# A change to a kernel

A Trainium2 kernel in raw Bass for eight cores. Each change is traced through the code before it is run; then its result is given, and at the end why.

## The inputs

From the reference program:

~~~python
kernel_name = 'mk_decoder_postln_d2_seqx_r4_b2a90a'
~~~

The reference program's inputs, by name, type and shape, before any split over the cores:

~~~text
x: float32 [4, 512, 256]
ctx_1024: float32 [4, 64, 256]
mask_Bx1xSxS2_bf0: bool [4, 1, 512, 64]
L0_attn_W_qkv: float32 [256, 768]
L0_attn_b_qkv: float32 [768]
L0_attn_W_out: float32 [256, 256]
L0_attn_b_out: float32 [256]
L0_xattn_Wq: float32 [256, 256]
L0_xattn_bq: float32 [256]
L0_xattn_Wk: float32 [256, 256]
L0_xattn_bk: float32 [256]
L0_xattn_Wv: float32 [256, 256]
L0_xattn_bv: float32 [256]
L0_xattn_Wo: float32 [256, 256]
L0_xattn_bo: float32 [256]
L0_ffn_routing_W: float32 [8, 256]
L0_ffn_expert_bias: float32 [8]
L0_ffn_sW1: float32 [256, 128]
L0_ffn_sb1: float32 [128]
L0_ffn_sW2: float32 [128, 256]
L0_ffn_sb2: float32 [256]
L0_ffn_rW1: float32 [8, 256, 128]
L0_ffn_rb1: float32 [8, 128]
L0_ffn_rW2: float32 [8, 128, 256]
L0_ffn_rb2: float32 [8, 256]
L1_attn_W: float32 [768, 256]
L1_attn_b: float32 [768]
L1_xattn_q_w: float32 [256, 256]
L1_xattn_q_b: float32 [256]
L1_xattn_k_w: float32 [256, 256]
L1_xattn_k_b: float32 [256]
L1_xattn_v_w: float32 [256, 256]
L1_xattn_v_b: float32 [256]
L1_xattn_o_w: float32 [256, 256]
L1_xattn_o_b: float32 [256]
L1_ffn_w_router: float32 [256, 8]
L1_ffn_w1: float32 [8, 256, 512]
L1_ffn_w3: float32 [8, 256, 512]
L1_ffn_w2: float32 [8, 512, 256]
L1_ffn_sw1: float32 [256, 512]
L1_ffn_sw3: float32 [256, 512]
L1_ffn_sw2: float32 [512, 256]
~~~

## The kernel

This version passes the check below. Parts that the changes do not touch are left out, as marked.

~~~python
from contextlib import ExitStack
import concourse.bass as bass
from concourse import mybir
F32 = mybir.dt.float32
F32R = mybir.dt.float32r
BF16 = mybir.dt.bfloat16
U8 = mybir.dt.uint8
U32 = mybir.dt.uint32
ALU = mybir.AluOpType
ACT = mybir.ActivationFunctionType
AX = mybir.AxisListType
P = 128
CORES = 8
B, S, D = 4, 512, 256
NT, KC = S // P, D // P
H, DH = 16, 16
SK = 64
NE = 8
HID1 = 512
HB1 = HID1 // P
EPS = 1e-5
# ... lines 22 to 24 left out
HALF = S // 2
HN = HALF // P
# ... lines 27 to 35 left out
SCALE_X = float(DH) ** -0.5
GONE = -3e38
CH = HB1 * (NE + 1)
NR, N13, N2, NM = 6, 4, 3, 3
GATES_AT = 6
AHEAD, BEHIND = 3, 3
# ... lines 42 to 81 left out
HALF_EVENTS = {
# ... lines 83 to 92 left out
    "dve_masked": {"x_sm": 2 * HN, "e_u": NE + 1},
    "dve_shifted": {"x_sub": 2 * HN, "e_ev": NE + 2},
# ... lines 95 to 97 left out
HALF_DMAS = "x_in xt_in".split()
SEMS = """w_c w_c2 w_bc w_aq w_akv w_rows w_rows2 w_o w_b w_d ctx_in pen_in f0_in pen cast setup a_pad a_one a_bias dve_own0 dve_own1 dve_owna
a_tq a_tkv a_qr a_kr a_q2 a_kt a_k2 a_vt a_v a_s a_mx a_nt a_qm a_st a_ex a_keep a_pv a_ot a_sa a_sp a_sat
c_tp c_ct c_k c_v c_kb0 c_kc c_kb1 c_vb
d_s d_mx d_ex d_vn d_out ln3_ag ln3_ep ln3_rs ln3_done dve_own
# ... lines 103 to 109 stand in the diff
            return ctx.enter_context(nc.sbuf_tensor(name, shape, dt))
        W = sb("W", [P, W_ALL])
        BR = sb("BR", [P, R_ALL])
        BC = sb("BC", [P, C_ALL])
        K = sb("K", [P, K_ALL])
        b2 = sb("b2", [NE, D])
# ... lines 116 to 118 left out
        fbuf = sb("fbuf", [P, NE + 1, 512])
# ... lines 120 to 125 left out
        raw2 = fbuf[:].rearrange("p a b -> p (a b)")[:, NR * 512:NR * 768].rearrange("p (n b) -> p n b", b=D)
        w13h, w13l = sb("w13h", [P, N13, 512], F32R), sb("w13l", [P, N13, 512], F32R)
        w2h, w2l = sb("w2h", [P, N2, D], F32R), sb("w2l", [P, N2, D], F32R)
        hmh, hml = sb("hmh", [P, NM, HALF], F32R), sb("hml", [P, NM, HALF], F32R)
        XTh, XTl = sb("XTh", [P, KC, HALF], F32R), sb("XTl", [P, KC, HALF], F32R)
        def both(name, shape, dt=F32):
            return [sb(f"{name}{h}", shape, dt) for h in range(2)]
        X, XT = both("X", [P, HN, D]), both("XT", [P, KC, HALF])
# ... lines 134 to 145 left out
        v_d = otok
# ... lines 147 to 154 left out
        ex = [r[:].rearrange("p (j s) -> p j s", j=HN) for r in r_d]
        hsF = r_c[1][:, 0:2 * HALF].rearrange("p (n s) -> p n s", n=2)
        hmF = r_c[1][:, 2 * HALF:5 * HALF].rearrange("p (n s) -> p n s", n=NM)
# ... lines 158 to 165 left out
        stats, mv = both("stats", [P, HN, 6]), both("mv", [P, HN, 2])
        veps, rstd = both("veps", [P, HN]), both("rstd", [P, HN])
# ... lines 168 to 171 left out
        cmb, cmbT = both("cmb", [P, HN, NE]), both("cmbT", [NE, HALF])
# ... lines 173 to 176 left out
        psum = ctx.enter_context(nc.psum_tensor("psum", [P, 8, 512], F32))
        bank = [psum[:, i, :] for i in range(8)]
# ... lines 179 to 194 left out
        f_w13 = [ctx.enter_context(nc.semaphore(f"f_w13_{i}")) for i in range(NR)]
        f_w2 = [ctx.enter_context(nc.semaphore(f"f_w2_{i}")) for i in range(NR)]
# ... lines 197 to 203 left out
            return BR[:, a:b]
        def col(name):
            a, b = CO[name]
            return BC[:, a:b]
        def const(name):
# ... lines 209 to 214 stand in the diff
            def mark(self, instruction):
                self.n += 1
                instruction.then_inc(self.sem, 1)
            def wait(self):
                self.engine.wait_ge(self.sem, self.n)
        with nc.Block() as block:
            @block.sync
            def _(sp):
                def load_first(c):
                    if c >= NR:
                        sp.wait_ge(s["f_13l"], c - NR + 1)
                    sp.dma_start(raw13[:, c % NR], experts[c, :, 0:512]).then_inc(f_w13[c % NR], 16)
                def load_second(c):
                    if c >= NR:
                        sp.wait_ge(s["f_2l"], c - NR + 1)
                    sp.dma_start(raw2[:, c % NR], experts[c, :, 512:768]).then_inc(f_w2[c % NR], 16)
                def load_weights(first, end, done):
                    a, b = WO[first][0], WO[end][0] if end else W_ALL
                    sp.dma_start(W[:, a:b], weights[:, a:b]).then_inc(s[done], 16)
                for h in range(2):
                    sp.dma_start(XT[h][:], xt[:, h * HALF:(h + 1) * HALF].rearrange("(k p) s -> p k s", p=P))\
                        .then_inc(group[h]["xt_in"], 16)
                    if h == 0:
                        load_weights("a_q", "a_kv", "w_aq")
                        sp.dma_start(BC[:, :], cols).then_inc(s["w_bc"], 16)
                        sp.dma_start(K[:, 0:K_FIRST], consts[:, 0:K_FIRST]).then_inc(s["w_c"], 16)
                        load_weights("a_kv", "x0_k", "w_akv")
                sp.dma_start(K[:, K_FIRST:], consts[:, K_FIRST:]).then_inc(s["w_c2"], 16)
                early = RO["x0_v"][1]
                for h in range(2):
                    sp.dma_start(X[h][:], x[h * HALF:(h + 1) * HALF].rearrange("(t p) d -> p t d", p=P))\
                        .then_inc(group[h]["x_in"], 16)
                    if h == 0:
                        sp.dma_start(BR[:, 0:early], rows[0:early].partition_broadcast(P)).then_inc(s["w_rows"], 16)
                        sp.dma_start(ctok[:, :], ctx_in).then_inc(s["ctx_in"], 16)
                        load_weights("x0_k", "a_o", "w_b")
                load_weights("a_o", "d_q", "w_o")
                sp.dma_start(mask8[:], mask.rearrange("(t p) k -> p t k", p=P)).then_inc(s["pen_in"], 16)
                sp.dma_start(BR[:, early:], rows[early:].partition_broadcast(P)).then_inc(s["w_rows2"], 16)
                sp.dma_start(fbuf[:], f0).then_inc(s["f0_in"], 16)
                sp.dma_start(b2[:, :], b2rows).then_inc(s["f0_in"], 16)
                load_weights("d_q", None, "w_d")
                for h in range(2):
                    sp.wait_ge(*at(h, "e_y", NE + 1))
                for c in range(CH + AHEAD + 1):
                    if c < CH:
# ... lines 261 to 269 stand in the diff
                def feature_major(dst, wt, m0, rhs):
                    for k in range(KC):
                        last = mm(dst, wt[:, k, m0:m0 + P], rhs[:, k, :], start=(k == 0), stop=(k == KC - 1))
                    return last
                def token_major(dst, src, t, wt):
                    for k in range(KC):
                        last = mm(dst, src[:, k, t * P:(t + 1) * P], wt[:, k, :], start=(k == 0), stop=(k == KC - 1))
# ... lines 277 to 347 left out
                def hide_later(group_, i):
# ... lines 349 to 352 left out
                    mm(bank[n % RING][:, P * g:P * (g + 1)], identb[:], causalb[:], start=False, stop=True,
                       skip_group_check=True).then_inc(s["a_s"], 1)
# ... lines 355 to 368 left out
                def turn_maxima(t):
                    pe.wait_ge(s["a_mx"], HPT * NJ * (t + 1))
                    if t == 0:
                        pe.wait_ge(s["a_qr"], NT)
                    elif t >= 2:
                        pe.wait_ge(s["a_sat"], t - 1)
                    tr(bank[3][:, 0:P], nm[t % 2][:], ident).then_inc(s["a_nt"], 1)
                def shifted(t, kb_, i, fill_first=False):
# ... lines 377 to 381 left out
                    elif m == 0:
                        pe.wait_ge(s["a_v"], NT)
# ... lines 384 to 424 left out
                def half(h):
                    m_, g = M[h], group[h]
                    def turn(src, done):
# ... lines 428 to 430 left out
                        last.then_inc(g[done], 1)
# ... lines 432 to 452 left out
                    else:
                        pe.wait_ge(s["a_ot"], NT)
# ... lines 455 to 458 left out
                    for blk in range(KC):
                        if blk:
                            yield
                        feature_major(m_[blk][:, 0:HALF], w("x0_q"), blk * P, XT[h]).then_inc(g["x_q"], 1)
# ... lines 463 to 465 left out
                    for u in range(2 * HN):
                        t, k = divmod(u, 2)
                        for i in range(4):
                            last = mm(m_[i][:, u * P:(u + 1) * P], qT[h][32 * i:32 * i + 32, k, t * P:(t + 1) * P],
                                      kb[0][32 * i:32 * i + 32, k, 2 * i:2 * i + 2, :], start=(u == 0), stop=True,
                                      skip_group_check=True)
# ... lines 472 to 514 left out
                    for e in range(NE + 2):
                        if e <= NE:
# ... lines 517 to 522 left out
                            feature_major(m_[e % 2][:, 0:HALF], fbuf[:, e, 0:D].rearrange("p (k n) -> p k n", k=KC),
                                          0, XT[h]).then_inc(g["e_h"], 1)
# ... lines 525 to 541 left out
                    pe.wait_ge(*at(h, "e_ev", NE))
# ... lines 543 to 548 left out
                    pe.wait_ge(*at(h, "e_ev", NE + 2))
# ... lines 550 to 602 left out
                def keep_warm(n, spare=bank[3]):
                    for _ in range(n):
                        mm(spare[:, :], identb[:], causalb[:].unsqueeze(1).to_broadcast([P, 4, P]), start=True, stop=True)
                for j in range(NT):
# ... lines 607 to 612 left out
                    for o in range(2):
                        for k in range(KC):
                            last = mm(bank[j][:, o * HALF:(o + 1) * HALF], kT[h][:, k, t * P:(t + 1) * P], qT[o][:, k, :],
                                      start=(k == 0), stop=(k == KC - 1))
                    last.then_inc(s["d_s"], 1)
                keep_warm(3, bank[5])
                for j in range(NT):
                    h, tk = divmod(j, HN)
# ... lines 621 to 629 stand in the diff
                    last = tr(bank[5][:, k * P:k * P + QW], X[0][0:QW, 0, k * P:(k + 1) * P], ident[0:QW, 0:QW])
                last.then_inc(s["xt4_ps"], 1)
                pe.wait_ge(s["xt4_a"], 1)
                for n, name in enumerate(("x1_q", "x1_qs")):
                    for blk in range(KC):
                        for k in range(KC):
                            last = mm(bank[6][:, (2 * n + blk) * QW:(2 * n + blk + 1) * QW],
                                      w(name)[:, k, blk * P:(blk + 1) * P], XT[0][:, k, 0:QW],
                                      start=(k == 0), stop=(k == KC - 1))
                last.then_inc(s["w_q"], 1)
                mm(bank[7][:, :], identb[:], windowb[:].unsqueeze(1).to_broadcast([P, 8, SK]), start=True, stop=False)
# ... lines 641 to 645 left out
                keep_warm(12)
                pe.wait_ge(s["w_ex"], 1)
                for pr in range(4):
                    last = tr(bank[5][:, pr * P:(pr + 1) * P], pb[0][:, 0, pr * P:(pr + 1) * P], ident)
                last.then_inc(s["w_tp"], 1)
                pe.wait_ge(s["w_pt"], 1)
                for k in range(KC):
                    for pr in range(4):
                        to = (4 * k + pr) * 2 * (DH + 1)
# ... lines 655 to 661 stand in the diff
                last.then_inc(s["w_op"], 1)
                pe.wait_ge(s["w_oa"], 1)
                for k in range(KC):
                    last = mm(bank[5][0:QW, 0:D], OT[0][:, k, 0:QW], w("x1_o")[:, k, :], start=(k == 0), stop=(k == KC - 1))
# ... lines 666 to 689 stand in the diff
                    (lh, ll), (rh, rl) = lhs, rhs
                    mm(dst, lh, rh, start=start, stop=False, skip_group_check=True)
                    mm(dst, ll, rh, start=False, stop=False, skip_group_check=True)
                    return mm(dst, lh, rl, start=False, stop=stop, skip_group_check=True)
                for k in range(CH + BEHIND):
                    if k < CH:
                        pe.wait_ge(s["f_13l"], k + 1)
                        if k >= 4:
                            pe.wait_ge(s["f_m"], k - 3)
                        if k == 0:
                            last = first_chunk()
                        for n in range(2 if k else 0):
                            for kc in range(KC):
                                w_at = slice((2 * n + kc) * P, (2 * n + kc + 1) * P)
                                last = split(FH[k % 4][:, n * HALF:(n + 1) * HALF],
                                             (w13h[:, k % N13, w_at], w13l[:, k % N13, w_at]),
# ... lines 706 to 713 stand in the diff
                                          start=(kc == 0), stop=(kc == KC - 1))
                        last.then_inc(s["q_lg"], 1)
# ... lines 716 to 732 stand in the diff
                def key_side(t):
                    act.wait_ge(s["a_kt"], t + 1)
                    A(K2[t], KT[t], ACT.Identity, bias=const("kones"), scale=const("krows")).then_inc(s["a_k2"], 1)
                def value_side(t):
                    act.wait_ge(s["a_vt"], t + 1)
                    act.wait_ge(s["a_one"], NT)
                    A(V2[t][:, :, :, 0:DH].rearrange("p g i e -> p (g i) e"),
                      bank[4 + t][:, :].rearrange("p (n e) -> p n e", e=2 * DH)[:, :, DH:2 * DH], ACT.Copy)\
# ... lines 741 to 749 left out
                def turned_sums(t):
                    act.wait_ge(s["a_sp"], t + 1)
                    src = bank[5 if t == NT - 1 else 3][:, P:(KC + 1) * P].rearrange("p (k s) -> p k s", k=KC)
                    A(XT[t // HN][:, :, (t % HN) * P:(t % HN + 1) * P], src, ACT.Copy).then_inc(s["a_sat"], 1)
                def half(h):
                    m_, g = M[h], group[h]
                    def turned(dst, ps, done):
                        act.wait_ge(*at(h, ps))
                        A(dst[:, 0, :], m_[2][:, 0:HALF], ACT.Copy).then_inc(g[done], 1)
# ... lines 759 to 769 left out
                    for blk in range(KC):
# ... lines 771 to 773 left out
                        A(qT[h][:, blk, :], m_[blk][:, 0:HALF], ACT.Identity, bias=col("x0_q")[:, blk:blk + 1],
                          scale=SCALE_X).then_inc(g["x_qt"], 1)
                    for u in range(2 * HN + 1):
# ... lines 777 to 783 left out
                        if u >= 1:
# ... lines 785 to 789 left out
                            A(ptb[h][:, b_ % 2, :], m_[b_ % 2][:, :], ACT.Copy).then_inc(g["x_pt"], 1)
# ... lines 791 to 794 left out
                    for e in range(NE + 1):
# ... lines 796 to 802 left out
                        if e == 0:
                            yield
                            act.wait_ge(*at(h, "g_a"))
                            A(ga[h][:, 1], ga[h][:, 0], ACT.Exp).then_inc(g["g_e"], 1)
                            yield
                            act.wait_ge(*at(h, "g_b1"))
                            A(ga[h][:, 4], ga[h][:, 2], ACT.Ln).then_inc(g["g_l"], 1)
                    yield
                    turned(XT[h], "xt3_ps", "xt3_a")
                    for blk in range(KC):
                        yield
                        act.wait_ge(*at(h, "d_qk", KC))
                        A(qT[h][:, blk, :], m_[0][:, blk * HALF:(blk + 1) * HALF], ACT.Identity,
                          bias=col("d_q")[:, blk:blk + 1], scale=1.0 / D).then_inc(g["d_q"], 1)
# ... lines 817 to 832 left out
                def split_first(c):
                    act.wait_ge(f_w13[c % NR], 16 * (c // NR + 1))
                    if c >= N13:
                        act.wait_ge(s["f_h"], c - N13 + 1)
                    A(w13h[:, c % N13], raw13[:, c % NR], ACT.Copy).then_inc(s["f_13h"], 1)
                def split_second(c):
                    act.wait_ge(f_w2[c % NR], 16 * (c // NR + 1))
                    if c >= N2:
                        act.wait_ge(s["f_y"], c - N2 + 1)
                    A(w2h[:, c % N2], raw2[:, c % NR], ACT.Copy).then_inc(s["f_2h"], 1)
                for c in range(AHEAD):
                    split_first(c)
                for j in range(NT):
                    h, t = divmod(j, HN)
                    act.wait_ge(s["d_mx"], j + 1)
                    A(ex[h][:, t, :], bank[j][:, :], ACT.Exp, bias=nmax[0][:, j:j + 1],
                      accum_out=rsum[0][:, j:j + 1]).then_inc(s["d_ex"], 1)
                act.wait_ge(s["xt4_ps"], 1)
                A(XT[0][:, :, 0:QW], bank[5][:, 0:KC * P].rearrange("p (k q) -> p k q", k=KC)[:, :, 0:QW], ACT.Copy)\
                    .then_inc(s["xt4_a"], 1)
                act.wait_ge(s["w_sub"], 1)
# ... lines 854 to 871 stand in the diff
                        if c >= NM:
                            act.wait_ge(s["f_y"], c - NM + 1)
                        A(hmh[:, c % NM, :], hmF[:, c % NM, :], ACT.Copy).then_inc(s["f_hh"], 1)
                    if k == GATES_AT:
                        act.wait_ge(s["q_a"], 1)
# ... lines 877 to 884 stand in the diff
                nought = pool.to_reg(0.0)
                def query_side(t):
                    pool.wait_ge(s["a_qr"], t + 1)
                    pool.tensor_tensor(Q2[t], QR[t % 2], qside[:], ALU.add).then_inc(s["a_q2"], 1)
                def keys_and_values(t):
                    pool.wait_ge(s["a_kr"], t + 1)
                    pool.tensor_tensor(KT[t].rearrange("p (r c) -> p r c", c=H), KR[t % 2].rearrange("p (r c) -> p r c", c=H),
                                       col("a_kv").unsqueeze(1).to_broadcast([P, HT, H]), ALU.add).then_inc(s["a_kt"], 1)
# ... lines 893 to 898 left out
                def half(h):
                    g = group[h]
                    def rsqrt(st):
                        pool.wait_ge(*at(h, f"ln{st}_ag"))
                        pool.tensor_scalar(veps[h][:], mv[h][:, :, 1], EPS, None, ALU.add).then_inc(g[f"ln{st}_ep"], 1)
                        pool.wait_ge(*at(h, f"ln{st}_ep"))
                        pool.tensor_tensor(rstd[h][:], veps[h][:], expo[:, 0:HN], ALU.pow).then_inc(g[f"ln{st}_rs"], 1)
                    def add_bias(st, name):
                        if st:
                            pool.wait_ge(*at(h, f"xt{st}_ps"))
                        else:
                            pool.wait_ge(group[h]["x_in"], 16)
                        pool.wait_ge(s["w_rows2" if st else "w_rows"], 16)
                        pool.tensor_tensor(X[h][:], X[h][:], row(name).unsqueeze(1).to_broadcast([P, HN, D]), ALU.add)\
                            .then_inc(g[f"x_bias{st}"], 1)
# ... lines 914 to 920 left out
                    rsqrt(0)
# ... lines 922 to 924 left out
                    rsqrt(1)
                    yield
                    add_bias(2, "f0_o")
                    yield
                    pool.wait_ge(*at(h, "g_c"))
                    pool.tensor_tensor(ga[h][:, 6], ga[h][:, 5], expo[:, 4:5].unsqueeze(1).to_broadcast([P, HN, NE]),
# ... lines 931 to 941 stand in the diff
                pool.wait_ge(s["w_c"], 16)
                pool.tensor_tensor(qside[:].rearrange("p (g r c) -> p g r c", g=NJ, c=H),
                                   col("a_q").unsqueeze(1).unsqueeze(1).to_broadcast([P, NJ, TR, H]),
                                   const("qside").unsqueeze(2).unsqueeze(3).to_broadcast([P, NJ, TR, H]), ALU.add)\
                    .then_inc(s["a_bias"], 1)
                pool.wait_ge(s["a_bias"], 1)
                for t in range(NT):
# ... lines 949 to 953 left out
                interleave("pool", half)
                def rest_of_first(c):
                    pool.wait_ge(s["f_13h"], c + 1)
                    pool.tensor_tensor(w13l[:, c % N13], raw13[:, c % NR], w13h[:, c % N13].bitcast(F32), ALU.subtract)\
# ... lines 958 to 964 stand in the diff
                    .then_inc(s["x1_bias"], 1)
                def rest_of_second(c):
# ... lines 967 to 979 stand in the diff
                def statistics(h, own):
                    own.wait()
                    for t in range(HN):
                        own.mark(V.bn_stats(stats[h][:, t, :], X[h][:, t, :]))
                    own.wait()
                    for t in range(HN):
                        last = V.bn_aggr(mv[h][:, t, :], stats[h][:, t, :])
                    return last
                def normalise(h, t):
                    return V.tensor_scalar(X[h][:, t, :], X[h][:, t, :], mv[h][:, t, 0:1], rstd[h][:, t:t + 1],
                                           ALU.subtract, ALU.mult)
                def pick(h, own):
# ... lines 992 to 994 left out
                    own.wait()
# ... lines 996 to 998 left out
                    own.wait()
                    own.mark(V.tensor_copy(ixf[h][:], ix[h][:]))
                    yield
                    own.wait()
# ... lines 1003 to 1006 left out
                    own.wait()
                def context():
# ... lines 1009 to 1011 left out
                    V.tensor_scalar(pen[:], mask8[:], GONE, 10.0, ALU.mult, ALU.mult).then_inc(s["pen"], 1)
# ... lines 1013 to 1018 left out
                    for blk in range(KC):
                        V.scalar_tensor_tensor(kr[:, 0, blk], kbank(1, blk), col("x1_k")[:, blk:blk + 1], rk[:, 0:SK],
                                               ALU.add, ALU.mult).then_inc(s["c_kc"], 1)
                        V.scalar_tensor_tensor(kr[:, 1, blk], kbank(2, blk), col("x1_ks")[:, blk:blk + 1],
                                               rk[:, SK:2 * SK], ALU.add, ALU.mult).then_inc(s["c_kc"], 1)
# ... lines 1024 to 1029 left out
                    V.tensor_tensor(kr[:, 2], kr[:, 0], kr[:, 1], ALU.add).then_inc(s["c_kc"], 1)
                    v.wait_ge(s["c_kc"], 5)
                    for blk in range(KC):
                        yield
                        V.tensor_tensor(kb[1][:, blk], kr[:, 2, blk].unsqueeze(1).to_broadcast([P, 8, SK]), blkmask,
                                        ALU.mult).then_inc(s["c_kb1"], 1)
# ... lines 1036 to 1045 left out
                def prepare():
                    v.wait_ge(s["w_bc"], 16)
                    V.tensor_scalar_mul(col("x0_q"), col("x0_q"), SCALE_X).then_inc(s["cast"], 1)
                    V.tensor_scalar_mul(col("d_q"), col("d_q"), 1.0 / D).then_inc(s["cast"], 1)
# ... lines 1050 to 1085 left out
                def attended_out(t):
# ... lines 1087 to 1089 left out
                    attn_own.wait()
                    V.tensor_tensor(SA[t % 2][:].rearrange("p (c e) -> p c e", e=DH), OTM[t % 2][:, :, 0:DH],
                                    over.to_broadcast([P, H, DH]), ALU.mult).then_inc(s["a_sa"], 1)
                attn_own = Own(v, s["dve_owna"])
                def half(h):
                    m_, g = M[h], group[h]
                    own = Own(v, s[f"dve_own{h}"])
                    def turned(dst, ps, done):
                        v.wait_ge(*at(h, ps))
                        V.tensor_copy(dst[:, 1, :], m_[3][:, 0:HALF]).then_inc(g[done], 1)
                    def add_result(done, bias):
                        v.wait_ge(*at(h, done))
                        v.wait_ge(*at(h, bias))
                        own.mark(V.tensor_tensor(X[h][:], m_[0][:, :].rearrange("p (t d) -> p t d", t=HN), X[h][:], ALU.add))
                    def norm_in(st):
                        statistics(h, own).then_inc(g[f"ln{st}_ag"], 1)
                    def norm_out(st):
                        v.wait_ge(*at(h, f"ln{st}_rs"))
                        for t in range(HN):
                            last = normalise(h, t)
                        last.then_inc(g[f"ln{st}_done"], 1)
# ... lines 1111 to 1135 left out
                    for u in range(2 * HN):
# ... lines 1137 to 1139 left out
                        V.tensor_tensor(sc[h][:, u].rearrange("p (i a) k -> p i a k", a=2),
                                        psum[:, 4 * h:4 * h + 4, u * P:(u + 1) * P].rearrange("p i (a k) -> p i a k", a=2),
                                        pen[:, HN * h + u // 2, :].unsqueeze(1).unsqueeze(1).to_broadcast([P, 4, 2, SK]),
                                        ALU.add).then_inc(g["x_sm"], 1)
                    for u in range(2 * HN):
# ... lines 1145 to 1149 left out
                        own.wait()
                        V.tensor_tensor(sc[h][:, u], sc[h][:, u], mx.unsqueeze(2).to_broadcast([P, 8, SK]), ALU.subtract)\
                            .then_inc(g["x_sub"], 1)
                    for t in range(HN):
# ... lines 1154 to 1158 left out
                        own.wait()
                        V.tensor_tensor(otok[h][:, t, :].rearrange("p (h e) -> p h e", e=DH), sums[:, :, 0:DH],
                                        over.to_broadcast([P, H, DH]), ALU.mult).then_inc(g["x_on"], 1)
# ... lines 1162 to 1173 left out
                    V.tensor_tensor(lg[h][:], m_[0][:, 0:HN * NE].rearrange("p (t e) -> p t e", e=NE),
                                    row("f0_r").unsqueeze(1).to_broadcast([P, HN, NE]), ALU.add).then_inc(g["g_ls"], 1)
                    v.wait_ge(*at(h, "g_ls"))
                    V.scalar_tensor_tensor(ga[h][:, 0], lg[h][:], -1.0, lg[h][:], ALU.mult, ALU.min).then_inc(g["g_a"], 1)
                    for _ in pick(h, own):
                        pass
                    def gate():
# ... lines 1181 to 1183 left out
                        V.tensor_scalar(G[:, 2], G[:, 1], 1.0, None, ALU.add).then_inc(g["g_b1"], 1)
                        v.wait_ge(*at(h, "g_b1"))
                        own.mark(V.tensor_scalar(G[:, 3], G[:, 2], -1.0, None, ALU.add))
                        own.wait()
                        own.mark(V.tensor_scalar(G[:, 5], G[:, 3], 0.0, None, ALU.is_equal))
                        own.mark(V.tensor_scalar(G[:, 6], G[:, 3], 1e-30, None, ALU.max))
                        own.wait()
                        own.mark(V.reciprocal(G[:, 3], G[:, 6]))
                        own.mark(V.tensor_tensor(G[:, 7], G[:, 5], G[:, 1], ALU.mult))
                        own.wait()
                        own.mark(V.tensor_tensor(G[:, 5], G[:, 3], G[:, 1], ALU.mult))
                        own.wait()
# ... lines 1196 to 1198 left out
                        own.wait()
                        own.mark(V.tensor_tensor(G[:, 6], G[:, 3], G[:, 7], ALU.add))
                        own.wait()
                        V.scalar_tensor_tensor(G[:, 5], lg[h][:], 0.0, G[:, 6], ALU.max, ALU.add).then_inc(g["g_c"], 1)
                        own.mark(V.tensor_tensor(G[:, 3], oh[h][:, 0], oh[h][:, 1], ALU.add))
                        own.wait()
                    def gate_end():
                        yield
                        v.wait_ge(*at(h, "g_p"))
                        V.tensor_tensor(cmb[h][:], ga[h][:, 6], ga[h][:, 3], ALU.mult).then_inc(g["g_cmb"], 1)
                        v.wait_ge(*at(h, "g_cmb"))
                        own.mark(V.tensor_scalar(ga[h][:, 7], cmb[h][:], 0.5, None, ALU.mult))
                        own.wait()
# ... lines 1212 to 1224 left out
                    for e in range(NE + 2):
                        if e <= NE:
                            yield
                            v.wait_ge(*at(h, "e_s", e + 1))
                            V.scalar_tensor_tensor(hx[h][:, e % 2, :], ht[h][:, e % 2, :], 1.0, hx[h][:, e % 2, :],
                                                   ALU.add, ALU.mult).then_inc(g["e_u"], 1)
# ... lines 1231 to 1240 left out
                    V.tensor_copy(cmbT[h][:], m_[1][0:NE, 0:HALF]).then_inc(g["e_ct"], 1)
                    yield
                    leave(NE + 1)
                    v.wait_ge(*at(h, "e_ev", NE + 2))
# ... lines 1245 to 1249 left out
                    for blk in range(KC):
                        yield
                        v.wait_ge(*at(h, "d_qk", 2 * KC))
                        V.tensor_scalar(kT[h][:, blk, :], m_[1][:, blk * HALF:(blk + 1) * HALF], col("d_k")[:, blk:blk + 1],
                                        None, ALU.add).then_inc(g["d_k"], 1)
                    yield
                    v.wait_ge(*at(h, "d_v"))
                    V.tensor_tensor(v_d[h][:], m_[2][:, :].rearrange("p (t d) -> p t d", t=HN),
                                    row("d_v").unsqueeze(1).to_broadcast([P, HN, D]), ALU.add).then_inc(g["d_va"], 1)
# ... lines 1259 to 1265 left out
                for t in range(2):
                    turn_queries(t)
                    turn_keys(t)
                    if t == 0:
                        v.wait_ge(s["w_c"], 16)
                        V.tensor_copy(identb[:], ident).then_inc(s["cast"], 1)
# ... lines 1272 to 1299 left out
                def over_sum(j):
                    h, t = divmod(j, HN)
                    v.wait_ge(s["d_ex"], j + 1)
                    own.mark(V.reciprocal(rinv[0][:, j:j + 1], rsum[0][:, j:j + 1]))
                    v.wait_ge(*at(h, "d_va"))
                    own.wait()
                    V.tensor_scalar(v_d[h][:, t, :], v_d[h][:, t, :], rinv[0][:, j:j + 1], None, ALU.mult)\
                        .then_inc(s["d_vn"], 1)
                for j in range(NT + 2):
                    if j < NT:
                        v.wait_ge(s["d_s"], j + 1)
# ... lines 1311 to 1325 stand in the diff
                    for blk in range(KC):
                        own.mark(V.scalar_tensor_tensor(qwa[:, n, blk, :], bank[6][:, (2 * n + blk) * QW:(2 * n + blk + 1) * QW],
                                                        col(name)[:, blk:blk + 1], rq[:, n * QW:(n + 1) * QW],
                                                        ALU.add, ALU.mult))
                own.wait()
# ... lines 1331 to 1342 stand in the diff
                own.mark(V.reciprocal(over, sums[:, :, DH:DH + 1]))
# ... lines 1344 to 1363 stand in the diff
                    V.tensor_copy(lg[0][:], bank[7][:, 0:HN * NE].rearrange("p (t e) -> p t e", e=NE)).then_inc(s["q_ls"], 1)
                    yield
                    v.wait_ge(s["q_ls"], 1)
                    yield from pick(0, own)
                    V.tensor_tensor(G[:, 0, :, 0:1], top[0][:, :, 1:2], top[0][:, :, 0:1], ALU.subtract).then_inc(s["q_a"], 1)
                    yield
                    v.wait_ge(s["q_e"], 1)
                    own.mark(V.tensor_scalar(G[:, 2, :, 0:1], G[:, 1, :, 0:1], 1.0, None, ALU.add))
                    own.wait()
                    own.mark(V.reciprocal(G[:, 3, :, 0:1], G[:, 2, :, 0:1]))
                    own.wait()
# ... lines 1375 to 1377 left out
                    own.wait()
                    own.mark(V.tensor_tensor(G[:, 6], oh[0][:, 1], G[:, 4, :, 0:1].to_broadcast([P, HN, NE]), ALU.mult))
                    own.wait()
                    yield
                    own.mark(V.tensor_tensor(G[:, 7], G[:, 5], G[:, 6], ALU.add))
                    own.wait()
                    V.tensor_scalar(cmb[0][:], G[:, 7], 0.5, None, ALU.mult).then_inc(s["q_cmb"], 1)
                    v.wait_ge(s["q_cmb"], 1)
                def evacuate(e):
                    y = bank[6 + e % 2]
                    v.wait_ge(s["f_y"], HB1 * (e + 1))
                    if e >= 1:
                        v.wait_ge(s["f_ev"], e)
                    if e == 0:
                        last = V.scalar_tensor_tensor(X[0][:], y[:, :].rearrange("p (t d) -> p t d", t=HN), 0.5,
                                                      X[0][:], ALU.mult, ALU.add)
                    else:
                        for t in range(HN):
                            last = V.scalar_tensor_tensor(X[0][:, t, :], y[:, t * D:(t + 1) * D],
                                                          cmb[0][:, t, e - 1:e], X[0][:, t, :], ALU.mult, ALU.add)
                    last.then_inc(s["f_ev"], 1)
                def rest_of_hidden(c):
                    v.wait_ge(s["f_hh"], c + 1)
                    V.tensor_tensor(hml[:, c % NM, :], hmF[:, c % NM, :], hmh[:, c % NM, :].bitcast(F32), ALU.subtract)\
                        .then_inc(s["f_hl"], 1)
                gate = gates()
                for k in range(CH):
                    h13 = bank[2 + k % 4]
                    v.wait_ge(s["f_s"], k + 1)
                    own.mark(V.scalar_tensor_tensor(hsF[:, k % 2, :], hsF[:, k % 2, :], 1.0, h13[:, 0:HALF],
                                                    ALU.add, ALU.mult))
                    if k >= 1:
                        rest_of_hidden(k - 1)
                    own.wait()
                    if k >= NM:
                        v.wait_ge(s["f_hh"], k - NM + 1)
                        v.wait_ge(s["f_hl"], k - NM + 1)
                    V.tensor_tensor(hmF[:, k % NM, :], h13[:, HALF:S], hsF[:, k % 2, :], ALU.mult).then_inc(s["f_m"], 1)
# ... lines 1416 to 1425 stand in the diff
    g = {k: np.asarray(v) for k, v in inputs.items()}
    def chunks(a):
        return np.ascontiguousarray(a.reshape(-1, P, a.shape[1]).transpose(1, 0, 2)).reshape(P, -1)
    e = np.arange(DH)
    third = [(np.arange(H)[:, None] * 3 * DH + n * DH + e[None, :]).ravel() for n in range(3)]
    f = np.arange(D)
# ... lines 1432 to 1470 left out
    own = [list(range(c * reach // 2, (c + 1) * reach // 2)) +
           list(range(reach + c * (blocks - reach) // 2, reach + (c + 1) * (blocks - reach) // 2)) for c in range(2)]
# ... lines 1473 to 1498 left out
    for core in range(CORES):
# ... lines 1500 to 1510 left out
    for core in range(CORES):
# ... lines 1512 to 1514 left out
~~~

## The check

Each version is built for the chip and then run in the instruction-level simulator with its race detector on. The run must end, and the outputs must be finite and agree with the reference within bounds. A version can fail by a data race, a semaphore race, a deadlock, NaN or inf, wrong values, a read of memory that it has not written, or a refusal by the build. The simulator fills memory that was never written with NaN and refuses most reads of bytes that still belong to an earlier tile. The race detector takes semaphore waits and drains, with what follows from them, as order. Queue order serves between TensorE's matmuls and transposes, except in the row-tile case below; on another engine it does not order a compute instruction's write after an earlier compute instruction's read, whatever the distance. It also counts as data races, when nothing orders them, two engines on one PSUM bank and 32-partition quadrant, reads included; two matmuls from different row tiles of one tiling mode into one bank and quadrant; and two Pool instructions in which different Q7 cores both read or both write the same 16 partitions, the cores being counted from each operand's start partition. A wait on an engine's compute instruction covers its earlier compute instructions. Most reads of SBUF or PSUM bytes last written under another tensor's name are refused, padding included.

## Change 1, to the kernel above

~~~diff
--- before.py
+++ after.py
@@ -103,7 +103,7 @@
 xt4_ps xt4_a x1_bias w_q w_qt w_s w_sub w_ex w_tp w_pt w_pv w_on w_op w_oa w_out
 ln4_ag ln4_ep ln4_rs ln4_done
 q_tp q_ta q_tv q_lg q_ls q_a q_e q_cmb
-q_xh q_xl q_xh1 q_xl1 f_13h f_13l f_2h f_2l f_h f_s f_m f_hh f_hl f_y f_ev ln5_ag ln5_ep ln5_rs f_ln f_out""".split()
+q_xh q_xl q_xh1 q_xl1 f_13h f_13l f_2h f_2l f_h f_s f_m f_hh f_hl f_y f_ev ln5_ag ln5_ep ln5_rs f_last f_ln f_out""".split()
 def decoder(nc, x, ctx_in, mask, weights, rows, cols, consts, b2rows, xt, f0, experts, out):
     with ExitStack() as ctx:
         def sb(name, shape, dt=F32):
@@ -209,6 +209,7 @@
             a, b = KO[name]
             return K[:, a:b]
         ident = const("ident")
+        LAST = [bank[6 - 6 * t][:, 0:D] for t in range(HN)]
         class Own:
             def __init__(self, engine, sem):
                 self.engine, self.sem, self.n = engine, sem, 0
@@ -261,9 +262,10 @@
                         load_first(c)
                     if c > AHEAD:
                         load_second(c - AHEAD - 1)
-                sp.wait_ge(s["f_ln"], HN)
-                sp.dma_start(out.rearrange("(t p) d -> p t d", p=P), X[0][:]).then_inc(s["f_out"], 16)
-                sp.wait_ge(s["f_out"], 16)
+                for t in range(HN):
+                    sp.wait_ge(s["f_ln"], t + 1)
+                    sp.dma_start(out[t * P:(t + 1) * P, :], X[0][:, t, :]).then_inc(s["f_out"], 16)
+                sp.wait_ge(s["f_out"], 16 * HN)
             @block.tensor
             def _(pe):
                 mm, tr = nc.tensor.matmul, nc.tensor.transpose
@@ -621,9 +623,10 @@
                     pe.wait_ge(s["d_ex"], j + 1)
                     pe.wait_ge(s["d_vn"], j + 1)
                     for t in range(HN):
-                        last = mm(bank[4][:, t * D:(t + 1) * D], ex[h][:, tk, t * P:(t + 1) * P], v_d[h][:, tk, :],
-                                  start=(j == 0 and t == 0), stop=(j == NT - 1), skip_group_check=True)
-                last.then_inc(s["d_out"], 1)
+                        last = mm(bank[4 + 2 * t][:, 0:D], ex[h][:, tk, t * P:(t + 1) * P], v_d[h][:, tk, :],
+                                  start=(j == 0), stop=(j == NT - 1), skip_group_check=True)
+                        if j == NT - 1:
+                            last.then_inc(s["d_out"], 1)
                 keep_warm(16)
                 pe.wait_ge(s["ln3_done"], 1)
                 for k in range(KC):
@@ -655,7 +658,13 @@
                         last = mm(bank[6][0:QW, to:to + 2 * (DH + 1)], ptb[0][:, 0, pr * P + k * QW:pr * P + (k + 1) * QW],
                                   vb[1][:, 4 * k + pr, :, :], start=True, stop=True)
                 last.then_inc(s["w_pv"], 1)
-                keep_warm(4)
+                def turn_tokens(t, n):
+                    pe.wait_ge(s["ln4_done"], n)
+                    for k in range(KC):
+                        last = tr(bank[k][:, t * P:(t + 1) * P], X[0][:, t, k * P:(k + 1) * P], ident)
+                    last.then_inc(s["q_tp"], 1)
+                turn_tokens(1, 1)
+                keep_warm(2)
                 pe.wait_ge(s["w_on"], 1)
                 for k in range(KC):
                     last = tr(bank[7][:, k * P:k * P + QW], otw[0:QW, k * P:(k + 1) * P], ident[0:QW, 0:QW])
@@ -666,24 +675,20 @@
                 last.then_inc(s["w_out"], 1)
                 keep_warm(14)
                 FH, FY = bank[2:6], bank[6:8]
-                for t in range(HN):
-                    pe.wait_ge(s["ln4_done"], t + 1)
-                    for k in range(KC):
-                        last = tr(bank[k][:, t * P:(t + 1) * P], X[0][:, t, k * P:(k + 1) * P], ident)
-                last.then_inc(s["q_tp"], 1)
+                turn_tokens(0, 2)
                 def first_chunk():
                     for n in range(2):
                         dst = FH[0][:, n * HALF:(n + 1) * HALF]
                         for kc in range(KC):
                             w_at = slice((2 * n + kc) * P, (2 * n + kc + 1) * P)
                             if n == 0:
-                                pe.wait_ge(s["q_xh" if kc == 0 else "q_xh1"], 1)
+                                pe.wait_ge(s["q_xh" if kc == 0 else "q_xh1"], HN)
                             mm(dst, w13h[:, 0, w_at], XTh[:, kc, :], start=(kc == 0), stop=False, skip_group_check=True)
                             mm(dst, w13l[:, 0, w_at], XTh[:, kc, :], start=False, stop=False, skip_group_check=True)
                         for kc in (1, 0):
                             w_at = slice((2 * n + kc) * P, (2 * n + kc + 1) * P)
                             if n == 0:
-                                pe.wait_ge(s["q_xl1" if kc else "q_xl"], 1)
+                                pe.wait_ge(s["q_xl1" if kc else "q_xl"], HN)
                             last = mm(dst, w13h[:, 0, w_at], XTl[:, kc, :], start=False, stop=(kc == 0), skip_group_check=True)
                     return last
                 def split(dst, lhs, rhs, start, stop):
@@ -706,8 +711,8 @@
                                              (XTh[:, kc, :], XTl[:, kc, :]), kc == 0, kc == KC - 1)
                         last.then_inc(s["f_h"], 1)
                     if k == 0:
-                        pe.wait_ge(s["q_ta"], 1)
-                        pe.wait_ge(s["q_tv"], 1)
+                        pe.wait_ge(s["q_ta"], HN)
+                        pe.wait_ge(s["q_tv"], HN)
                         for t in range(HN):
                             for kc in range(KC):
                                 last = mm(FY[1][:, t * NE:(t + 1) * NE], XT[0][:, kc, t * P:(t + 1) * P], w("f1_r")[:, kc, :],
@@ -716,17 +721,27 @@
                     if k >= BEHIND:
                         c = k - BEHIND
                         e, hb = divmod(c, HB1)
-                        pe.wait_ge(s["f_hl"], c + 1)
-                        pe.wait_ge(s["f_2l"], c + 1)
+                        if c < CH - 1:
+                            pe.wait_ge(s["f_hl"], c + 1)
+                            pe.wait_ge(s["f_2l"], c + 1)
+                        else:
+                            pe.wait_ge(f_w2[c % NR], 16 * (c // NR + 1))
+                            pe.wait_ge(s["f_m"], c + 1)
                         if hb == 0 and e == 1:
                             pe.wait_ge(s["q_ls"], 1)
                         if hb == 0 and e >= 2:
                             pe.wait_ge(s["f_ev"], e - 1)
                         for t in range(HN):
                             toks = slice(t * P, (t + 1) * P)
-                            last = split(FY[e % 2][:, t * D:(t + 1) * D], (hmh[:, c % NM, toks], hml[:, c % NM, toks]),
-                                         (w2h[:, c % N2], w2l[:, c % N2]), hb == 0 and t == 0, hb == HB1 - 1)
-                        last.then_inc(s["f_y"], 1)
+                            dst = LAST[t] if e == NE else FY[e % 2][:, t * D:(t + 1) * D]
+                            if c == CH - 1:
+                                mm(dst, hmF[:, c % NM, toks], raw2[:, c % NR], start=False, stop=True, skip_group_check=True)\
+                                    .then_inc(s["f_last"], 1)
+                            else:
+                                last = split(dst, (hmh[:, c % NM, toks], hml[:, c % NM, toks]), (w2h[:, c % N2], w2l[:, c % N2]),
+                                             hb == 0 and (t == 0 or e == NE), hb == HB1 - 1)
+                        if c < CH - 1:
+                            last.then_inc(s["f_y"], 1)
             @block.scalar
             def _(act):
                 A = nc.scalar.activation
@@ -854,18 +869,23 @@
                 A(pb[0][:, 0, :], sc[0][:, 0, :, :].rearrange("p a b -> p (a b)"), ACT.Exp).then_inc(s["w_ex"], 1)
                 act.wait_ge(s["w_tp"], 1)
                 A(ptb[0][:, 0, :], bank[5][:, :], ACT.Copy).then_inc(s["w_pt"], 1)
+                def turned_tokens(t, n):
+                    toks = slice(t * P, (t + 1) * P)
+                    act.wait_ge(s["q_tp"], n)
+                    A(XTh[:, 0, toks], bank[0][:, toks], ACT.Copy).then_inc(s["q_xh"], 1)
+                    A(XT[0][:, 0, toks], bank[0][:, toks], ACT.Copy).then_inc(s["q_ta"], 1)
+                turned_tokens(1, 1)
                 act.wait_ge(s["w_op"], 1)
                 A(OT[0][:, :, 0:QW], bank[7][:, 0:KC * P].rearrange("p (k q) -> p k q", k=KC)[:, :, 0:QW], ACT.Copy)\
                     .then_inc(s["w_oa"], 1)
-                act.wait_ge(s["q_tp"], 1)
-                A(XTh[:, 0, :], bank[0][:, 0:HALF], ACT.Copy).then_inc(s["q_xh"], 1)
-                A(XT[0][:, 0, :], bank[0][:, 0:HALF], ACT.Copy).then_inc(s["q_ta"], 1)
-                for k in range(CH + 1):
-                    if k < CH:
-                        act.wait_ge(s["f_h"], k + 1)
-                        if k >= 2:
-                            act.wait_ge(s["f_m"], k - 1)
-                        A(hsF[:, k % 2, :], bank[2 + k % 4][:, 0:HALF], ACT.Tanh, scale=0.5).then_inc(s["f_s"], 1)
+                turned_tokens(0, 2)
+                for k in range(CH):
+                    if k >= CH - AHEAD:
+                        split_second(k - 1)
+                    act.wait_ge(s["f_h"], k + 1)
+                    if k >= 2:
+                        act.wait_ge(s["f_m"], k - 1)
+                    A(hsF[:, k % 2, :], bank[2 + k % 4][:, 0:HALF], ACT.Tanh, scale=0.5).then_inc(s["f_s"], 1)
                     if k >= 1:
                         c = k - 1
                         act.wait_ge(s["f_m"], c + 1)
@@ -877,8 +897,8 @@
                         A(ga[0][:, 1, :, 0:1], ga[0][:, 0, :, 0:1], ACT.Exp).then_inc(s["q_e"], 1)
                     if k < CH - AHEAD:
                         split_first(k + AHEAD)
-                    if k >= 1:
-                        split_second(k - 1)
+                        if k >= 1:
+                            split_second(k - 1)
             @block.gpsimd
             def _(pool):
                 expo = const("expo")
@@ -931,11 +951,12 @@
                                        ALU.pow).then_inc(g["g_p"], 1)
                     yield
                     rsqrt(2)
-                def rsqrt(st):
-                    pool.wait_ge(s[f"ln{st}_ag"], HN)
-                    pool.tensor_scalar(veps[0][:], mv[0][:, :, 1], EPS, None, ALU.add).then_inc(s[f"ln{st}_ep"], 1)
-                    pool.wait_ge(s[f"ln{st}_ep"], 1)
-                    pool.tensor_tensor(rstd[0][:], veps[0][:], expo[:, 0:HN], ALU.pow).then_inc(s[f"ln{st}_rs"], 1)
+                def rsqrt(st, t, n):
+                    pool.wait_ge(s[f"ln{st}_ag"], n)
+                    pool.tensor_scalar(veps[0][:, t:t + 1], mv[0][:, t, 1:2], EPS, None, ALU.add).then_inc(s[f"ln{st}_ep"], 1)
+                    pool.wait_ge(s[f"ln{st}_ep"], n)
+                    pool.tensor_tensor(rstd[0][:, t:t + 1], veps[0][:, t:t + 1], expo[:, 0:1], ALU.pow)\
+                        .then_inc(s[f"ln{st}_rs"], 1)
                 for t in range(NT):
                     pool.memset(V2[t], 1.0).then_inc(s["a_one"], 1)
                 pool.wait_ge(s["w_bc"], 16)
@@ -958,7 +979,8 @@
                         .then_inc(s["f_13l"], 1)
                 for c in range(AHEAD):
                     rest_of_first(c)
-                rsqrt(3)
+                rsqrt(3, 0, 1)
+                rsqrt(3, 1, 2)
                 pool.wait_ge(s["xt4_ps"], 1)
                 pool.wait_ge(s["ln3_done"], HN)
                 pool.tensor_tensor(X[0][:], X[0][:], row("x1_o").unsqueeze(1).to_broadcast([P, HN, D]), ALU.add)\
@@ -967,13 +989,15 @@
                     pool.wait_ge(s["f_2h"], c + 1)
                     pool.tensor_tensor(w2l[:, c % N2], raw2[:, c % NR], w2h[:, c % N2].bitcast(F32), ALU.subtract)\
                         .then_inc(s["f_2l"], 1)
-                rsqrt(4)
-                for c in range(AHEAD, CH + AHEAD + 1):
+                rsqrt(4, 1, 1)
+                rsqrt(4, 0, 2)
+                for c in range(AHEAD, CH + AHEAD):
                     if c < CH:
                         rest_of_first(c)
                     if c > AHEAD:
                         rest_of_second(c - AHEAD - 1)
-                rsqrt(5)
+                rsqrt(5, 0, 1)
+                rsqrt(5, 1, 2)
             @block.vector
             def _(v):
                 V = nc.vector
@@ -1311,15 +1335,19 @@
                         V.tensor_reduce(nmax[0][:, j:j + 1], bank[j][:, :], AX.X, ALU.max, negate=True).then_inc(s["d_mx"], 1)
                     if j >= 2:
                         over_sum(j - 2)
-                v.wait_ge(s["d_out"], 1)
+                def tile_statistics(st, t):
+                    own.wait()
+                    own.mark(V.bn_stats(stats[0][:, t, :], X[0][:, t, :]))
+                    own.wait()
+                    V.bn_aggr(mv[0][:, t, :], stats[0][:, t, :]).then_inc(s[f"ln{st}_ag"], 1)
                 v.wait_ge(*at(0, "xt3_ps"))
-                own.mark(V.tensor_tensor(X[0][:], bank[4][:, :].rearrange("p (t d) -> p t d", t=HN), X[0][:], ALU.add))
-                def layernorm(st, done):
-                    statistics(0, own).then_inc(s[f"ln{st}_ag"], HN)
-                    v.wait_ge(s[f"ln{st}_rs"], 1)
-                    for t in range(HN):
-                        normalise(0, t).then_inc(s[done], 1)
-                layernorm(3, "ln3_done")
+                for t in range(HN):
+                    v.wait_ge(s["d_out"], t + 1)
+                    own.mark(V.tensor_tensor(X[0][:, t, :], bank[4 + 2 * t][:, 0:D], X[0][:, t, :], ALU.add))
+                    tile_statistics(3, t)
+                for t in range(HN):
+                    v.wait_ge(s["ln3_rs"], t + 1)
+                    normalise(0, t).then_inc(s["ln3_done"], 1)
                 v.wait_ge(s["w_q"], 1)
                 rq = const("ropeq")
                 for n, name in enumerate(("x1_q", "x1_qs")):
@@ -1331,12 +1359,16 @@
                 for blk in range(KC):
                     V.tensor_tensor(qw[:, blk, blk * QW:(blk + 1) * QW], qwa[:, 0, blk, :], qwa[:, 1, blk, :], ALU.add)\
                         .then_inc(s["w_qt"], 1)
+                v.wait_ge(s["x1_bias"], 1)
+                tile_statistics(4, 1)
                 cur = sc[0][:, 0]
                 v.wait_ge(s["w_s"], 1)
                 scored = bank[7][:, :].rearrange("p (h k) -> p h k", k=SK)
                 own.mark(V.tensor_reduce(wmax[:], scored, AX.X, ALU.max))
                 own.wait()
                 V.tensor_tensor(cur, scored, wmax[:].unsqueeze(2).to_broadcast([P, 8, SK]), ALU.subtract).then_inc(s["w_sub"], 1)
+                v.wait_ge(s["ln4_rs"], 1)
+                normalise(0, 1).then_inc(s["ln4_done"], 1)
                 v.wait_ge(s["w_pv"], 1)
                 sums = bank[6][0:QW, 0:H * (DH + 1)].rearrange("p (h e) -> p h e", e=DH + 1)
                 over = rinv[0][0:QW, 0:H].unsqueeze(2)
@@ -1344,20 +1376,25 @@
                 own.wait()
                 V.tensor_tensor(otw[0:QW, :].rearrange("p (h e) -> p h e", e=DH), sums[:, :, 0:DH],
                                 over.to_broadcast([QW, H, DH]), ALU.mult).then_inc(s["w_on"], 1)
+                def turned_tokens(t, n):
+                    toks = slice(t * P, (t + 1) * P)
+                    v.wait_ge(s["q_tp"], n)
+                    V.tensor_copy(XTh[:, 1, toks], bank[1][:, toks]).then_inc(s["q_xh1"], 1)
+                    v.wait_ge(s["q_xh1"], n)
+                    V.tensor_tensor(XTl[:, 1, toks], bank[1][:, toks], XTh[:, 1, toks].bitcast(F32), ALU.subtract)\
+                        .then_inc(s["q_xl1"], 1)
+                    v.wait_ge(s["q_xh"], n)
+                    v.wait_ge(s["q_ta"], n)
+                    V.tensor_tensor(XTl[:, 0, toks], bank[0][:, toks], XTh[:, 0, toks].bitcast(F32), ALU.subtract)\
+                        .then_inc(s["q_xl"], 1)
+                    V.tensor_copy(XT[0][:, 1, toks], bank[1][:, toks]).then_inc(s["q_tv"], 1)
+                turned_tokens(1, 1)
                 v.wait_ge(s["w_out"], 1)
-                v.wait_ge(s["x1_bias"], 1)
                 own.mark(V.tensor_tensor(X[0][0:QW, 0, :], bank[5][0:QW, 0:D], X[0][0:QW, 0, :], ALU.add))
-                layernorm(4, "ln4_done")
-                v.wait_ge(s["q_tp"], 1)
-                V.tensor_copy(XTh[:, 1, :], bank[1][:, 0:HALF]).then_inc(s["q_xh1"], 1)
-                v.wait_ge(s["q_xh1"], 1)
-                V.tensor_tensor(XTl[:, 1, :], bank[1][:, 0:HALF], XTh[:, 1, :].bitcast(F32), ALU.subtract)\
-                    .then_inc(s["q_xl1"], 1)
-                v.wait_ge(s["q_xh"], 1)
-                v.wait_ge(s["q_ta"], 1)
-                V.tensor_tensor(XTl[:, 0, :], bank[0][:, 0:HALF], XTh[:, 0, :].bitcast(F32), ALU.subtract)\
-                    .then_inc(s["q_xl"], 1)
-                V.tensor_copy(XT[0][:, 1, :], bank[1][:, 0:HALF]).then_inc(s["q_tv"], 1)
+                tile_statistics(4, 0)
+                v.wait_ge(s["ln4_rs"], 2)
+                normalise(0, 0).then_inc(s["ln4_done"], 1)
+                turned_tokens(0, 2)
                 def gates():
                     G = ga[0]
                     v.wait_ge(s["q_lg"], 1)
@@ -1416,10 +1453,15 @@
                     next(gate, None)
                     if k >= HB1 + BEHIND and (k - BEHIND) % HB1 == 0:
                         evacuate((k - BEHIND) // HB1 - 1)
-                rest_of_hidden(CH - 1)
-                evacuate(NE)
-                v.wait_ge(s["f_ev"], NE + 1)
-                layernorm(5, "f_ln")
+                v.wait_ge(s["f_ev"], NE)
+                for t in range(HN):
+                    v.wait_ge(s["f_last"], t + 1)
+                    own.mark(V.scalar_tensor_tensor(X[0][:, t, :], LAST[t],
+                                                    cmb[0][:, t, NE - 1:NE], X[0][:, t, :], ALU.mult, ALU.add))
+                    tile_statistics(5, t)
+                for t in range(HN):
+                    v.wait_ge(s["ln5_rs"], t + 1)
+                    normalise(0, t).then_inc(s["f_ln"], 1)
 def kernel(**inputs):
     import numpy as np
     from concourse.bass_utils import run_bass_kernel_spmd
~~~

### Trace

1. The hunks in order.
- `SEMS`: adds `f_last`.
- `LAST`: bank 6 for t=0, bank 0 for t=1, 256 columns each.
- SP: two output DMAs, each behind `f_ln`, with a final wait of 32.
- PE decoder output: tile t goes to bank 4+2t, with `d_out` incremented per tile.
- PE `turn_tokens(1, 1)` moves before the window output; `turn_tokens(0, 2)` comes after it.
- PE waits on `q_xh`, `q_xh1`, `q_xl`, `q_xl1`, `q_ta` and `q_tv` rise to HN=2.
- PE last chunk, c=35: one plain F32 matmul per tile from `hmF` and `raw2`, incrementing `f_last`.
- ACT: `turned_tokens` per tile. The loop ends at k=35 and `split_second` is reordered.
- Pool: `rsqrt(st, t, n)` on single columns; `rest_of_second` ends one chunk earlier.
- V: per-tile statistics, per-tile turned copies and a new tail.

2. Decoder output banks. At j=0 both tiles use `start=(j == 0)`, now in separate banks, so neither clears the other's bits. Does anything still read bank 6? Half 1's `d_va` copy on V reads `m_[2]`, which is bank 6. PE waits `d_vn >= 1`, an increment V issues after both halves' work, and that wait covers V's earlier instructions. At j=3, PE increments `d_out` for t=0, then writes bank 6 while V reads bank 4. V reads bank 6 only at `d_out >= 2`. These are separate banks, so no collision arises.

3. Is bank 6 free when `x1_q` is written there? PE first passes `pe.wait_ge(s["ln3_done"], 1)`. V does both adds before `normalise(0, 0)`, so that increment covers the bank 6 read. Closed.

4. Layer norm 3. `tile_statistics` starts with `own.wait()`, covering the X add, and waits again before `bn_aggr`. Pool waits `ln3_ag >= 1`, then 2; `ln3_ep` reaches 1, then 2, from Pool's own in-order calls. V normalises t after `ln3_rs >= t + 1`. `veps[0][:, t:t+1]`, `mv[0][:, t, 1:2]` and `expo[:, 0:1]` are all [P,1] in SBUF, legal for Pool. Column 0 of the old `expo[:, 0:HN]` operand stood beside rstd column 0; for t=1 column 0 must equal column 1. The constant's contents are not printed, but one exponent serves all of the old rsqrt's token tiles in a value-correct kernel, so the two columns agree.

5. Layer norm 4, tile 1. V waits `x1_bias`, which Pool issues after `ln3_done >= 2`. Does V overwrite `mv[:,1]` while its own earlier normalise still reads it? The chain `ln3_done` → Pool → `x1_bias` → V orders that read. `stats[:,1]` was read by the `bn_aggr` that incremented `ln3_ag`, which `ln3_rs` covers. Pool rewrites veps column 1 after its pow read: `ln3_rs` → V → `ln4_ag` orders it. The window attention adds only to `X[0][0:QW, 0, :]`, so tile 1 is final after the bias, and normalising it early keeps the values.

6. Early transposes. V issues `normalise(0, 1)` after `w_sub` and `ln4_rs >= 1`, before it waits for `w_pv`. PE issues `w_pv`, then waits `ln4_done >= 1`. ACT issues `w_pt` before it waits `q_tp >= 1`. Is there a cycle? PE's next wait, `w_on`, is produced by V before V's `turned_tokens(1, 1)`. V there needs `q_xh` and `q_ta`, which ACT produces before waiting `w_op`. `w_op` comes from PE after `w_on`. No cycle.

7. Bank 0 and bank 1 between tiles. PE writes tile 0's transposes only at `ln4_done >= 2`. V issues `normalise(0, 0)` after its tile 1 reads of both banks, and those followed `v.wait_ge(s["q_xh"], n)` and the `q_ta` wait, which cover ACT's reads. V and ACT are also kept apart on bank 0 by those waits: V reads it only after both ACT copies of that tile. For tile 0 the same holds with n=2. No collision.

8. XT and XTh. ACT's tile 1 write of `XT[0]` uses columns 128:256 and follows `q_tp`, which is after PE's `x1_q` reads. PE begins the hidden matmuls only with `q_xh`, `q_xh1`, `q_xl1` and `q_xl` at 2. The router waits `q_ta` and `q_tv` at 2. Each semaphore gets exactly two increments from one engine.

9. Expert loop counts: CH=4·9=36. ACT's `split_second` runs c=0..31 at k=1..32, then c=32, 33, 34 at k=33, 34, 35: 35 in total. Pool runs c=3..38, so `rest_of_second` covers 0..34. Hidden splits cover c=0..34 at k=1..35. PE asks at most `f_hl >= 35` and `f_2l >= 35`. All counts meet.

10. Does the early `split_second` deadlock? At k=33, `split_second(32)` waits `f_y >= 30`, made by PE trip 32 with c=29, which needs `f_hl` 30 and `f_2l` 30, both from ACT trip 30. At k=35, `split_second(34)` waits `f_y >= 32`, made by PE trip 34 with c=31, which needs ACT trip 32 and `f_m >= 31`. V's `evacuate(7)` at k=35 needs `f_y >= 32`, again PE trip 34. V's `rest_of_hidden(34)` needs ACT trip 35, whose tanh needs `f_h` 36 from PE trip 35. That trip's hidden part waits `f_m >= 32`, already made. Closed.

11. Last expert, e=8. At c=32, PE waits `f_ev >= 7`, so expert 6 is out of bank 6. Bank 0 was last read by ACT and V before `q_ta` and `q_xl` reached 2, which PE awaited. `start` is true for both tiles since `e == NE`, and each has its own bank; the Trainium skill's PSUM page makes the cleared region one bank, so expert 7 in bank 7 is safe. c=33 and 34 accumulate.

12. The plain matmul at c=35. The `raw2` slot is 35 % 6 = 5, whose sixth load gives 96, exactly `16 * (35 // 6 + 1)`. SP's `load_second(35)` waits `f_2l >= 30`, so chunk 29 is no longer read. The `hmF` slot is 2, written by V with `f_m` 36, and nothing overwrites it. Both operands are F32, the output is 256 fp32 columns in one bank, and `start=False` adds to set bits. The product of the full values replaces the three-part split.

13. Tail. V performs `evacuate` for 0..7, so `f_ev >= 8` is reachable. It reads bank 6 at `f_last >= 1` while PE writes bank 0. Weight `cmb[..., 7]` is e-1 for e=8. For `stats` and `mv`, earlier readers are covered by `ln4_rs`, and by `ln4_done` → PE → `q_tp` → V. Pool's rstd write waits `ln5_ag`, after V's layer norm 4 reads. Tile 0's output DMA reads only `X[0][:, 0, :]` while tile 1 is normalised. Both DMAs add 16 and the only wait is for the full 32, so no partial count is trusted. The row slices match `(t p)` order.

14. Every suspicion closes. The riskiest new access is PE's second transpose into banks 0 and 1 while tile 1's copies may still be reading; V's order before `normalise(0, 0)`, with its waits on `q_xh` and `q_ta`, closes it. The unprinted exponent constant and unprinted middle lines leave a small remainder. The forecast is that the version should pass.

Verdict before the run: it passes the check (chance of passing: 88 in 100).

### Result

The version passed the check. It also gave the right result on a Trainium2 chip.

## Why change 1 passed

A near version failed with a data race:

~~~text
PsumBankConflict: PSUM bank conflict (core 0): DVE READ(psum) and the earlier PE WRITE(psum) both use PSUM bank 4, partitions 0-31, and nothing orders them: the earlier instruction is PE instruction #643 and engine DVE is only synchronized with PE instructions through #642.
Prior Instruction I-1224 :  PE Matmult out=[dt.float32@psum_set+2304:[[4096, 128], [1, 256]]] in=[dt.float32@r_a1_set+256:[[2048, 128], [1, 256]], dt.float32@r_d1_set+640:[[1024, 128], [1, 128]]] start_tensor_calc=False stop_tensor_calc=True tile_size=(128, 128) tile_position=(0, 0)  update:S[d_out]++1
[cut]
~~~

From that version to this one:

~~~diff
--- before.py
+++ after.py
@@ -210,4 +210,5 @@
             return K[:, a:b]
         ident = const("ident")
+        LAST = [bank[6 - 6 * t][:, 0:D] for t in range(HN)]
         class Own:
             def __init__(self, engine, sem):
@@ -623,6 +624,6 @@
                     pe.wait_ge(s["d_vn"], j + 1)
                     for t in range(HN):
-                        last = mm(bank[4][:, t * D:(t + 1) * D], ex[h][:, tk, t * P:(t + 1) * P], v_d[h][:, tk, :],
-                                  start=(j == 0 and t == 0), stop=(j == NT - 1), skip_group_check=True)
+                        last = mm(bank[4 + 2 * t][:, 0:D], ex[h][:, tk, t * P:(t + 1) * P], v_d[h][:, tk, :],
+                                  start=(j == 0), stop=(j == NT - 1), skip_group_check=True)
                         if j == NT - 1:
                             last.then_inc(s["d_out"], 1)
@@ -733,10 +734,11 @@
                         for t in range(HN):
                             toks = slice(t * P, (t + 1) * P)
+                            dst = LAST[t] if e == NE else FY[e % 2][:, t * D:(t + 1) * D]
                             if c == CH - 1:
-                                mm(FY[e % 2][:, t * D:(t + 1) * D], hmF[:, c % NM, toks], raw2[:, c % NR], start=False,
-                                   stop=True, skip_group_check=True).then_inc(s["f_last"], 1)
+                                mm(dst, hmF[:, c % NM, toks], raw2[:, c % NR], start=False, stop=True, skip_group_check=True)\
+                                    .then_inc(s["f_last"], 1)
                             else:
-                                last = split(FY[e % 2][:, t * D:(t + 1) * D], (hmh[:, c % NM, toks], hml[:, c % NM, toks]),
-                                             (w2h[:, c % N2], w2l[:, c % N2]), hb == 0 and t == 0, hb == HB1 - 1)
+                                last = split(dst, (hmh[:, c % NM, toks], hml[:, c % NM, toks]), (w2h[:, c % N2], w2l[:, c % N2]),
+                                             hb == 0 and (t == 0 or e == NE), hb == HB1 - 1)
                         if c < CH - 1:
                             last.then_inc(s["f_y"], 1)
@@ -1342,5 +1344,5 @@
                 for t in range(HN):
                     v.wait_ge(s["d_out"], t + 1)
-                    own.mark(V.tensor_tensor(X[0][:, t, :], bank[4][:, t * D:(t + 1) * D], X[0][:, t, :], ALU.add))
+                    own.mark(V.tensor_tensor(X[0][:, t, :], bank[4 + 2 * t][:, 0:D], X[0][:, t, :], ALU.add))
                     tile_statistics(3, t)
                 for t in range(HN):
@@ -1455,5 +1457,5 @@
                 for t in range(HN):
                     v.wait_ge(s["f_last"], t + 1)
-                    own.mark(V.scalar_tensor_tensor(X[0][:, t, :], bank[6 + NE % 2][:, t * D:(t + 1) * D],
+                    own.mark(V.scalar_tensor_tensor(X[0][:, t, :], LAST[t],
                                                     cmb[0][:, t, NE - 1:NE], X[0][:, t, :], ALU.mult, ALU.add))
                     tile_statistics(5, t)
~~~

The easiest place to break was the split of one PE completion into one per token tile. V now starts on tile 0 after `v.wait_ge(s["d_out"], t + 1)` with t=0, while PE may still write tile 1. The line that keeps this legal is `last = mm(bank[4 + 2 * t][:, 0:D], ...)`: tile 0 is in bank 4 and tile 1 in bank 6, so the read and the write share no bank.

The near version kept both tiles in bank 4. Its message names a PE matmul at `psum_set+2304`, which lies in bank 4's upper 256 columns, with `update:S[d_out]++1`. That is tile 1's last matmul. DVE was synchronised only through the PE instruction before it. The reading DVE instruction is not printed, but the only DVE read of bank 4 placed between the first and the second `d_out` is tile 0's add of `bank[4][:, t * D:(t + 1) * D]`.

The deciding rule is in the check's text and the PSUM page: two engines on one bank and quadrant collide, even at different columns.

The tail had the same shape: both tiles in bank 6 behind `f_last`. `LAST` puts them in banks 6 and 0. The printed message does not reach that second place. With separate banks each tile needs its own first `start`, which `start=(j == 0)` and `(t == 0 or e == NE)` supply.

The trace in hindsight. The forecast was right. Step 2 decided it for the decoder output ("These are separate banks, so no collision arises"), and step 13 applied the same to the tail. Recounted: CH = 4·9 = 36; 35 second splits, c=0 to 34; slot 35 % 6 = 5, sixth load, 96; `f_ev` reaches 8 from expert 0 to 7.

Two steps are worded too strongly, and neither changes the verdict. Step 8 says that PE begins the hidden matmuls only with all four `q_x*` semaphores at 2; in `first_chunk` the first matmuls wait only for `q_xh`, and `q_xh1`, `q_xl1` and `q_xl` are awaited later, each before the matmul that reads its data. Step 7 says that V's tile 1 reads followed the `q_xh` and `q_ta` waits; its first two reads of bank 1 come before them, but ACT's turned copies read only bank 0. The other steps hold.

Step 2 rests partly on left-out lines: PE's `d_v` writes and the tail of `half`. Step 4 infers that two exponent columns agree, from values not printed. Step 8's `x1_q` order uses printed waits. The pass settles the exponent doubt and, for the simulator, the left-out middle lines; the chip run gave the right result too.

To carry over. When one completion count is split so that another engine may read the first PSUM tile while TensorE still writes the next, check that the tiles lie in different banks (or quadrants), and that the first matmul in each bank (and quadrant) carries its own `start`.
